# Final scatter of the expert outputs: zero-padded routing weights and full-tile matmuls that accumulate in PSUM

A Trainium2 kernel in raw Bass, reviewed for correctness before it was run.

## The reference

~~~python
import numpy as np
import jax
import jax.numpy as jnp
def _softmax(x, axis=-1):
    return jax.nn.softmax(x, axis=axis)
def _gelu(x):
    return jax.nn.gelu(x, approximate=True)
def _silu(x):
    return jax.nn.silu(x)
def _sigmoid(x):
    return jax.nn.sigmoid(x)
def _layernorm(x, axis=-1, eps=1e-05):
    m = jnp.mean(x, axis=axis, keepdims=True)
    v = jnp.var(x, axis=axis, keepdims=True)
    return (x - m) / jnp.sqrt(v + eps)
def _scatter_add(tgt, idx, src, axis=0):
    return tgt.at[idx].add(src)
def _segment_sum(src, seg, n):
    return jax.ops.segment_sum(src, seg, n)
kernel_name = 'mk_decoder_preln_d1_seqx_r2_550fe2'
def setup_inputs(seed: int=0):
    np.random.seed(seed)
    _w = jnp.asarray
    def _rec_inputs():
        import jax
        import jax.numpy as jnp
        _rk = jax.random.key(seed)
        x = -0.0002928 + 1 * jax.random.normal(jax.random.fold_in(_rk, 1), (16, 224, 512), jnp.float32)
        _lenS = 224 - jax.random.randint(jax.random.fold_in(_rk, 7), (16,), 0, max(1, 224 // 4) + 1, jnp.int32)
        _lenS2 = 750 - jax.random.randint(jax.random.fold_in(_rk, 8), (16,), 0, max(1, 750 // 4) + 1, jnp.int32)
        _ctx_512P = jax.random.normal(jax.random.fold_in(_rk, 11), (16, 16, 256), jnp.float32)
        _ctx_512c = jax.random.dirichlet(jax.random.fold_in(_rk, 511), 0.3 * jnp.ones((16,), jnp.float32), (16, 750))
        _ctx_512t = jnp.einsum('bsk,bkd->bsd', _ctx_512c, _ctx_512P)
        _ctx_512t = _ctx_512t * jax.lax.rsqrt(jnp.mean(jnp.square(_ctx_512t)) + 1e-12) * 0.953939
        ctx_512 = -0.000514642 + 1.00011 * (_ctx_512t + 0.3 * jax.random.normal(jax.random.fold_in(_rk, 611), (16, 750, 256), jnp.float32))
        return (x, ctx_512)
    x, ctx_512 = _rec_inputs()
    def _L0_attn_setup():
        import jax, jax.numpy as jnp
        import numpy as np
        D_MODEL = 512
        RANK = 128
        INIT_ALPHA = 0.5
        key = jax.random.key(seed)
        ks = jax.random.split(key, 12)
        D, R = (D_MODEL, RANK)
        s = 0.02
        return {'x': jax.random.normal(ks[0], (4, 1024, D), dtype=jnp.float32), 'Wq': jax.random.normal(ks[1], (D, D), dtype=jnp.float32) * s, 'Wk': jax.random.normal(ks[2], (D, D), dtype=jnp.float32) * s, 'Wo': jax.random.normal(ks[3], (D, D), dtype=jnp.float32) * s, 'U_b': jax.random.normal(ks[4], (D, R), dtype=jnp.float32) * s, 'V_b': jax.random.normal(ks[5], (D, R), dtype=jnp.float32) * s, 'W_b': jax.random.normal(ks[6], (D, R), dtype=jnp.float32) * s, 'bias_b': jnp.zeros((D,), dtype=jnp.float32), 'U_t': jax.random.normal(ks[7], (D, R), dtype=jnp.float32) * s, 'V_t': jax.random.normal(ks[8], (D, R), dtype=jnp.float32) * s, 'W_t': jax.random.normal(ks[9], (D, R), dtype=jnp.float32) * s, 'X_t': jax.random.normal(ks[10], (D, R), dtype=jnp.float32) * s, 'bias_t': jnp.zeros((D,), dtype=jnp.float32), 'alpha': jnp.asarray(INIT_ALPHA, dtype=jnp.float32)}
    _L0_attn_all = _L0_attn_setup()
    _L0_attn_in = {k: v for k, v in _L0_attn_all.items() if k in ('Wq', 'Wk', 'Wo', 'U_b', 'V_b', 'W_b', 'bias_b', 'U_t', 'V_t', 'W_t', 'X_t', 'bias_t', 'alpha')}
    del _L0_attn_all
    def _L0_xattn_setup():
        import jax, jax.numpy as jnp
        import numpy as np
        DIM = 512
        LATENT_DIM = 256
        NUM_HEADS = 16
        HEAD_DIM = DIM // NUM_HEADS
        SCALE = HEAD_DIM ** (-0.5)
        key = jax.random.key(seed)
        k1, k2, k3, k4, k5 = jax.random.split(key, 5)
        B, xN, zN = (2, 1024, 1024)
        x = jax.random.normal(k1, (B, xN, DIM), dtype=jnp.float32)
        z = jax.random.normal(k2, (B, zN, LATENT_DIM), dtype=jnp.float32)
        Wq = jax.random.normal(k3, (DIM, DIM), dtype=jnp.float32) * DIM ** (-0.5)
        Wkv = jax.random.normal(k4, (2 * DIM, LATENT_DIM), dtype=jnp.float32) * LATENT_DIM ** (-0.5)
        Wo = jax.random.normal(k5, (DIM, DIM), dtype=jnp.float32) * DIM ** (-0.5)
        return {'x': x, 'z': z, 'Wq': Wq, 'Wkv': Wkv, 'Wo': Wo}
    _L0_xattn_all = _L0_xattn_setup()
    _L0_xattn_in = {k: v for k, v in _L0_xattn_all.items() if k in ('Wq', 'Wkv', 'Wo')}
    del _L0_xattn_all
    def _L0_ffn_setup():
        import jax, jax.numpy as jnp
        import numpy as np
        B, S, D, E, H, K = (64, 1024, 512, 32, 2048, 8)
        key = jax.random.key(seed)
        k0, k1, k2, k3 = jax.random.split(key, 4)
        x = jax.random.normal(k0, (B, S, D), jnp.float32)
        gate_w = jax.random.normal(k1, (E, D), jnp.float32) * (1.0 / np.sqrt(D))
        gate_b = jnp.zeros((E,), jnp.float32)
        w1 = jax.random.normal(k2, (E, D + 1, H), jnp.float32) * (1.0 / np.sqrt(D + 1))
        w2 = jax.random.normal(k3, (E, H + 1, D), jnp.float32) * (1.0 / np.sqrt(H + 1))
        return {'x': x, 'gate_w': gate_w, 'gate_b': gate_b, 'w1': w1, 'w2': w2}
    _L0_ffn_all = _L0_ffn_setup()
    _L0_ffn_in = {k: v for k, v in _L0_ffn_all.items() if k in ('gate_w', 'gate_b', 'w1', 'w2')}
    del _L0_ffn_all
    return {'x': x, 'ctx_512': ctx_512, 'L0_attn_Wq': _L0_attn_in['Wq'], 'L0_attn_Wk': _L0_attn_in['Wk'], 'L0_attn_Wo': _L0_attn_in['Wo'], 'L0_attn_U_b': _L0_attn_in['U_b'], 'L0_attn_V_b': _L0_attn_in['V_b'], 'L0_attn_W_b': _L0_attn_in['W_b'], 'L0_attn_bias_b': _L0_attn_in['bias_b'], 'L0_attn_U_t': _L0_attn_in['U_t'], 'L0_attn_V_t': _L0_attn_in['V_t'], 'L0_attn_W_t': _L0_attn_in['W_t'], 'L0_attn_X_t': _L0_attn_in['X_t'], 'L0_attn_bias_t': _L0_attn_in['bias_t'], 'L0_attn_alpha': _L0_attn_in['alpha'], 'L0_xattn_Wq': _L0_xattn_in['Wq'], 'L0_xattn_Wkv': _L0_xattn_in['Wkv'], 'L0_xattn_Wo': _L0_xattn_in['Wo'], 'L0_ffn_gate_w': _L0_ffn_in['gate_w'], 'L0_ffn_gate_b': _L0_ffn_in['gate_b'], 'L0_ffn_w1': _L0_ffn_in['w1'], 'L0_ffn_w2': _L0_ffn_in['w2']}
def reference(x, ctx_512, L0_attn_Wq, L0_attn_Wk, L0_attn_Wo, L0_attn_U_b, L0_attn_V_b, L0_attn_W_b, L0_attn_bias_b, L0_attn_U_t, L0_attn_V_t, L0_attn_W_t, L0_attn_X_t, L0_attn_bias_t, L0_attn_alpha, L0_xattn_Wq, L0_xattn_Wkv, L0_xattn_Wo, L0_ffn_gate_w, L0_ffn_gate_b, L0_ffn_w1, L0_ffn_w2):
    import jax
    import jax.numpy as jnp
    def _L0_attn_ref(x, Wq, Wk, Wo, U_b, V_b, W_b, bias_b, U_t, V_t, W_t, X_t, bias_t, alpha):
        import jax, jax.numpy as jnp
        import numpy as np
        D_MODEL = 512
        RANK = 128
        INIT_ALPHA = 0.5
        B, T, D = x.shape
        Q = x @ Wq.T
        K = x @ Wk.T
        counts = jnp.arange(1, T + 1, dtype=x.dtype)[None, :, None]
        Z = jnp.cumsum(x, axis=1) / counts
        a_b = Q @ V_b
        c_b = jnp.cumsum(K @ W_b, axis=1)
        bil = a_b * c_b @ U_b.T
        a_t = Q @ V_t
        c_t = jnp.cumsum(K @ W_t, axis=1)
        z_t = Z @ X_t
        tri = a_t * z_t * c_t @ U_t.T
        out = (bil + alpha * tri) / counts + (bias_b + alpha * bias_t)
        return out @ Wo.T
    def _L0_xattn_ref(x, z, Wq, Wkv, Wo):
        import jax, jax.numpy as jnp
        import numpy as np
        DIM = 512
        LATENT_DIM = 256
        NUM_HEADS = 16
        HEAD_DIM = DIM // NUM_HEADS
        SCALE = HEAD_DIM ** (-0.5)
        B, xN, _ = x.shape
        _, zN, _ = z.shape
        Q = (x @ Wq.T).reshape(B, xN, NUM_HEADS, HEAD_DIM)
        KV = (z @ Wkv.T).reshape(B, zN, 2, NUM_HEADS, HEAD_DIM)
        K = KV[:, :, 0]
        V = KV[:, :, 1]
        attn = jnp.einsum('bqhd,bkhd->bhqk', Q, K) * SCALE
        attn = jax.nn.softmax(attn, axis=-1)
        O = jnp.einsum('bhqk,bkhd->bqhd', attn, V).reshape(B, xN, DIM)
        return O @ Wo.T
    def _L0_ffn_ref(x, gate_w, gate_b, w1, w2):
        import jax, jax.numpy as jnp
        import numpy as np
        B, S, D, E, H, K = (64, 1024, 512, 32, 2048, 8)
        b, s, d = x.shape
        logits = jnp.einsum('bsd,ed->bse', x, gate_w) + gate_b
        probs = jax.nn.softmax(logits, axis=-2)
        vals_t, idx_t = jax.lax.top_k(probs.transpose(0, 2, 1), K)
        vals = vals_t.transpose(0, 2, 1)
        idx = idx_t.transpose(0, 2, 1)
        flat_idx = idx.reshape(b, K * E)
        tok = jnp.take_along_axis(x, flat_idx[:, :, None], axis=1)
        tok = tok.reshape(b, K, E, d)
        merged = jnp.einsum('bked,bke->bed', tok, vals)
        ones = jnp.ones(merged.shape[:-1] + (1,), merged.dtype)
        h = jnp.einsum('bei,eih->beh', jnp.concatenate([merged, ones], -1), w1)
        h = jax.nn.gelu(h, approximate=False)
        o = jnp.einsum('bej,ejo->beo', jnp.concatenate([h, ones], -1), w2)
        out_tok = jnp.einsum('beo,bke->bkeo', o, vals).reshape(b, K * E, d)
        out = jnp.zeros_like(x).at[jnp.arange(b)[:, None], flat_idx].add(out_tok)
        return out
    x = x + _L0_attn_ref(_layernorm(x, axis=-1), L0_attn_Wq, L0_attn_Wk, L0_attn_Wo, L0_attn_U_b, L0_attn_V_b, L0_attn_W_b, L0_attn_bias_b, L0_attn_U_t, L0_attn_V_t, L0_attn_W_t, L0_attn_X_t, L0_attn_bias_t, L0_attn_alpha)
    x = x + _L0_xattn_ref(_layernorm(x, axis=-1), ctx_512, L0_xattn_Wq, L0_xattn_Wkv, L0_xattn_Wo)
    x = x + _L0_ffn_ref(_layernorm(x, axis=-1), L0_ffn_gate_w, L0_ffn_gate_b, L0_ffn_w1, L0_ffn_w2)
    return x
_drawn_inputs = setup_inputs
def setup_inputs(seed=0):
    import zlib
    import numpy as np
    out = dict(_drawn_inputs(seed))
    spreads = {'L0_attn_bias_b': (0.0, 0.8), 'L0_attn_bias_t': (0.0, 2.0), 'L0_ffn_gate_b': (0.0, 0.8)}
    factors = {'L0_attn_Wq': 8.0,
     'L0_attn_Wk': 8.0,
     'L0_attn_U_b': 8.0,
     'L0_attn_V_b': 8.0,
     'L0_attn_W_b': 8.0,
     'L0_attn_U_t': 8.0,
     'L0_attn_V_t': 8.0,
     'L0_attn_W_t': 8.0,
     'L0_attn_X_t': 8.0,
     'ctx_512': 4.086,
     'L0_xattn_Wq': 8.0,
     'L0_xattn_Wkv': 3.671,
     'L0_xattn_Wo': 3.692,
     'L0_ffn_gate_w': 8.0,
     'L0_ffn_w1': 8.0,
     'L0_ffn_w2': 8.0}
    for name, (base, spread) in spreads.items():
        noise = np.random.default_rng([zlib.crc32(name.encode()), seed]).standard_normal(out[name].shape)
        drawn = base * np.exp(spread * noise) if base else spread * noise
        out[name] = jnp.asarray(drawn.astype(out[name].dtype))
    for name, factor in factors.items():
        out[name] = (out[name] * factor).astype(out[name].dtype)
    return out
~~~

## The kernel before

This version passed the check below.

Parts that the change does not touch are left out, as marked.

~~~python
from contextlib import ExitStack
import concourse.bass as bass
from concourse import mybir
F32 = mybir.dt.float32
F32R = mybir.dt.float32r
ALU = mybir.AluOpType
ACT = mybir.ActivationFunctionType
AX = mybir.AxisListType
P = 128
BANK = 512
TOPK = 8
EPS = 1e-5
NEG = -3.0e38
TIMETABLE = (
    [(0, s, j) for s, j in ((1, "v4"), (2, "v5"), (3, "q3"), (4, "k3.0"), (5, "k3.1"), (6, "xt0"),
                            (7, "xt1"), (9, "pz"), (11, "out0"), (11, "out1"), (15, "pc"),
                            (15, "pa"))]
    + [(1, s, j) for s, j in ((4, "mix0"), (4, "mix1"), (5, "ct0"), (5, "ct1"), (5, "ct2"),
                              (7, "ct3"), (8, "yt0"), (9, "yt1"), (11, "q0"), (13, "k0.0"),
                              (13, "k0.1"))]
    + [(2, s, j) for s, j in ((0, "rt0"), (1, "rt1"), (3, "gate"), (8, "q1"), (10, "k1.0"),
                              (11, "k1.1"), (13, "wt0"), (14, "wt1"))]
# ... lines 23 to 25 left out
NEXT = {"xt0", "xt1", "pz", "pc", "pa", "mix0", "mix1", "yt0", "yt1", "ct0", "ct1", "ct2", "ct3",
        "q0", "k0.0", "k0.1", "q1", "k1.0", "k1.1", "q2", "k2.0", "k2.1", "v0", "v1", "v2", "v3"}
PAST = {"out0", "out1", "rt0", "rt1", "gate", "wt0", "wt1", "merge", "mt"}
ORDER = [j for _, _, j in TIMETABLE]
STEPS = 16
UNIT_AT = 1
PV_AT = {6: 0, 10: 1}
LAST_PV_AT = 1
SUM_AT = {6: 0, 10: 1, 14: 2}
TURN_AT = 11
ROWS_AT = 14
LATE_AT = 2
MAXIMA = ((3, 0, 3, 0, 0, 2, 2, 1, 2, 2, 1),
# ... lines 39 to 41 left out
def maxima_at(kt, s):
    done = sum(MAXIMA[kt][:s])
    return range(done, done + sum(MAXIMA[kt][s:s + 1]))
def build(nc, x, ctx_in, aWq, aWk, aWo, U_b, V_b, W_b, bias_b, U_t, V_t, W_t, X_t, bias_t, alpha,
          xWq, xWkv, xWo, gate_w, gate_b, w1, w2, out):
    B, T, D = x.shape
    _, S, DC = ctx_in.shape
    R = V_b.shape[1]
    E, _, H = w1.shape
    NH = 16
    HD = D // NH
    SCALE = float(HD) ** -0.5
    KD, KC = D // P, DC // P
    TT = T // 2
    SK = 125
    NK = S // SK
    SC = (0, 376, S)
    G = KD
    LAST = B - 1
    assert T == 224 and NK * SK == S and R == P and G == 4 and 4 * HD == P and E == 32
    PRO = ["xt0", "xt1", "pz", "pc", "pa", "ct0", "ct1", "ct2", "ct3", "mix0", "mix1", "v0", "v1",
           "yt0", "yt1", "q0", "k0.0", "k0.1", "q1", "k1.0", "k1.1", "q2", "k2.0", "k2.1", "v2", "v3"]
    assert set(PRO) == NEXT and PRO[-2:] == ORDER[-2:]
    SEQ = {"pro": PRO, "first": [j for j in ORDER if j not in PAST], "mid": ORDER,
           "last": [j for j in ORDER if j not in NEXT], "tail": [j for j in ORDER if j in PAST]}
    N_PRO, N_FIRST, N_MID = len(PRO), len(SEQ["first"]), len(ORDER)
    BASE = {"pro": 0, "first": N_PRO, "mid": N_PRO + N_FIRST - N_MID,
# ... lines 69 to 78 left out
    def before(job, kind, b):
# ... lines 80 to 88 left out
        return PRO[n - 2], b
    es = ExitStack()
    with es:
        def sem(name):
            return es.enter_context(nc.semaphore(name))
        def sb(stack, name, shape, dt=F32):
            return stack.enter_context(nc.sbuf_tensor(name, shape, dt))
        bank = [es.enter_context(nc.psum_tensor(f"bank{i}", [P, BANK], F32)) for i in range(8)]
        router = nc.dram_tensor("router", [B, E, T], F32).ap()
        o_rows = nc.dram_tensor("o_rows", [B, E, D], F32).ap()
        ident = sb(es, "ident", [P, P])
        merged_T = sb(es, "merged_T", [P, KD, E, B])
        b1_rows = sb(es, "b1_rows", [P, BANK])
        b1_loaded = sem("b1_loaded")
        SLOTS = 8
        D1, H1 = KD * P, H
        HC = H // BANK
        HT = BANK // P
        chunk_in = [sem(f"chunk_in{i}") for i in range(SLOTS)]
        ones = sb(es, "ones", [P, T])
        small = sb(es, "small", [P, 3, 2])
        halves, minus, eps_tile = small[:, 0, :], small[:, 1, :], small[:, 2, :]
        relay = sb(es, "relay", [1, 8])
        bias_row = sb(es, "bias_row", [TT, D])
        wo_T = sb(es, "wo_T", [P, KD, D])
        gate_T = sb(es, "gate_T", [P, KD, E])
        gate_bias = sb(es, "gate_bias", [E, 1])
        home = ExitStack()
        filled = [0]
        top = nc.sbuf_bytes_remaining
        def inside(name, rows, shape, dt=F32):
            n = 4
            for d in shape:
                n *= d
            filled[0] += -(-n // 32) * 32
            return sb(home, name, [rows] + shape, dt)
        def end_slot():
            rest = -filled[0] % (8 * H) // 4
# ... lines 127 to 154 left out
        with ExitStack() as st:
# ... lines 156 to 176 left out
            s_bias = sem("s_bias")
            def rows(w):
                return w.rearrange("(k p) n -> p k n", p=P)
            loads = [("xq", n_xq[:], rows(xWq)), ("ao", n_ao[:], rows(aWo)),
                     ("xo", n_xo[:], rows(xWo)), ("kv", n_kv[:], rows(xWkv)),
                     ("gate", n_gate[:], gate_w), ("aq", n_aq[:], rows(aWq)),
                     ("vb", vv[:, :, 0:R], rows(V_b)), ("vt", vv[:, :, R:2 * R], rows(V_t)),
                     ("ak", n_ak[:], rows(aWk)), ("wb", ww[:, :, 0:R], rows(W_b)),
                     ("wt", ww[:, :, R:2 * R], rows(W_t)), ("ub", uu[:, 0], rows(U_b)),
                     ("ut", uu[:, 1], rows(U_t)), ("xt", in_z[:], rows(X_t)),
                     ("gb", gate_bias[:], gate_b.rearrange("(p o) -> p o", o=1)),
                     ("bb", bcol[:, 0, :], bias_b.rearrange("(k p) -> p k", p=P)),
# ... lines 189 to 202 left out
            NF = len(flips)
            N_SETUP = NF + 1 + 2 * KD + 2 + 1 + 1
            with nc.Block() as block:
                @block.sync
                def _(sp):
# ... lines 208 to 214 left out
                    for name in ("gb", "xt"):
                        sp.wait_ge(loaded[name], 16)
                @block.gpsimd
                def _(pool):
                    nc.gpsimd.memset(ident[:], 0.0).then_inc(s_iz, 1)
                    pool.wait_ge(s_iz, 1)
                    nc.gpsimd.affine_select(out=ident[:], in_=ident[:], compare_op=ALU.not_equal,
                                            fill=1.0, base=0, pattern=[[-1, P]],
                                            channel_multiplier=1).then_inc(s_id, 1)
                    nc.gpsimd.memset(halves, -0.5)
                    nc.gpsimd.memset(minus, -1.0)
                    nc.gpsimd.memset(eps_tile, EPS)
                    nc.gpsimd.memset(relay[:], 0.0)
                @block.tensor
                def _(pe):
# ... lines 230 to 352 left out
        home.close()
        ring = sb(es, "ring", [P, SLOTS, 2 * H])
        lay = ExitStack()
        x1 = sb(lay, "x1", [TT, 2, D])
# ... lines 357 to 433 left out
        OUT = {"xt0": (xt_ready, 2, 0), "xt1": (xt_ready, 2, 1), "pz": (scanned, 3, 0),
# ... lines 435 to 476 left out
        with nc.Block() as block:
            @block.sync
            def _(sp):
# ... lines 480 to 514 left out
                def keep_weight(b):
                    sp.wait_ge(weight_ready, b + 1)
                    sp.dma_start(router[bass.ds(b, 1), :, :].rearrange("o e t -> e (o t)"),
                                 weight[0:E, :]).then_inc(router_stored, 16)
                def first_weights(slots):
# ... lines 520 to 568 left out
                sp.wait_ge(router_stored, 16 * B)
            @block.gpsimd
            def _(pool):
                def fill_constants():
                    pool.drain()
                    nc.gpsimd.memset(weight[:], 0.0).then_inc(constants, 1)
                    nc.gpsimd.memset(merged[:], 0.0).then_inc(constants, 1)
                    pool.wait_ge(constants, 2)
                    for i in range(G):
                        nc.gpsimd.memset(k_st[i][3 * HD:3 * HD + 2, :, :].bitcast(F32), 1.0
                                         ).then_inc(constants, 1)
                    pool.wait_ge(constants, 6)
                def root(which, n):
                    pool.drain()
                    pool.wait_ge(agg_done, n * 2 + 2)
                    nc.gpsimd.tensor_tensor(rstd[:, which, :], mean_var[:, which, :, 1],
                                            eps_tile[0:TT], ALU.add).then_inc(eps_done, 1)
                    nc.gpsimd.tensor_tensor(shift[:, which, :], mean_var[:, which, :, 0],
                                            minus[0:TT], ALU.mult).then_inc(eps_done, 1)
                    pool.wait_ge(eps_done, n * 3 + 2)
                    nc.gpsimd.tensor_tensor(rstd[:, which, :], rstd[:, which, :],
                                            halves[0:TT], ALU.pow).then_inc(eps_done, 1)
                    pool.wait_ge(eps_done, n * 3 + 3)
                    nc.gpsimd.tensor_tensor(shift[:, which, :], shift[:, which, :],
                                            rstd[:, which, :], ALU.mult).then_inc(rstd_done, 1)
                def bias(b):
                    pool.drain()
                    pool.wait_ge(xh_ready, b * 4 + 2)
                    nc.gpsimd.tensor_tensor(x_in[:], x_in[:],
                                            bias_row[:].unsqueeze(1).to_broadcast([TT, 2, D]),
                                            ALU.add).then_inc(x_bias_ready, 1)
                def keep(b):
                    pool.drain()
                    pool.wait_ge(x1_ready, b * 2 + 2)
                    if not (isint(b) and b == 0):
                        pool.wait_ge(x2_ready, b * 2)
                    nc.gpsimd.tensor_tensor(
                        x1_kept[:], x1[:], ones[0:TT, 0:1].unsqueeze(2).to_broadcast([TT, 2, D]),
                        ALU.mult).then_inc(x1_kept_ready, 1)
                def sum_keys(b, kt, c):
# ... lines 609 to 612 left out
                    if c == 0:
                        if not (isint(b) and b == 0 and kt == 0):
                            pool.wait_ge(den_done, b * 4 + kt)
                        nc.gpsimd.tensor_tensor(psum_keys[:], lo, hi, ALU.add
                                                ).then_inc(keys_summed, 1)
                        return
                    pool.wait_ge(keys_summed, (b * 4 + kt) * 3 + c)
                    nc.gpsimd.tensor_tensor(psum_keys[:], psum_keys[:], lo, ALU.add
                                            ).then_inc(pool_chain, 1)
                    pool.wait_ge(pool_chain, (b * 4 + kt) * 2 + c)
                    nc.gpsimd.tensor_tensor(psum_keys[:], psum_keys[:], hi, ALU.add
                                            ).then_inc(keys_summed, 1)
                def step(kind, b):
# ... lines 626 to 980 left out
            def _(pe):
# ... lines 982 to 1070 left out
                def scores(b, kt, n):
# ... lines 1072 to 1080 left out
                    nc.tensor.matmul(bank[2 + n % 3][0:TT, 0:SC[c + 1] - SC[c]],
                                     q_st[slot][0:3 * HD, j, t * TT:(t + 1) * TT],
                                     k_st[slot][0:3 * HD, j, chunk(c)],
                                     start=True, stop=True).then_inc(s_full1, 1)
                def turn_max(b, kt):
                    pe.wait_ge(q_max_ready, b * 4 + (kt + 1))
                    nc.tensor.transpose(bank[2][0:8, 0:TT], q_max[:], ident[0:TT, 0:TT]
                                        ).then_inc(s_full1, 1)
                def scores_T(b, kt, u):
                    c, j = u // 4, u % 4
                    slot = kt
                    if u == 0:
                        pe.wait_ge(max_stacked[slot], b * 32 + 32)
                        if isint(b) and b == 0:
                            pe.wait_ge(constants, 6)
                    if not (isint(b) and b == 0 and kt == 0 and u < 2):
                        pe.wait_ge(probs_ready, (b * 4 + kt) * 12 + (u - 1))
                    for kk in range(2):
                        k = 2 * c + kk
                        last = nc.tensor.matmul(bank[5 + u % 2][0:SK, kk * T:(kk + 1) * T],
                                                k_st[slot][:, j, k * SK:(k + 1) * SK],
                                                q_st[slot][:, j, :], start=True, stop=True)
                    last.then_inc(scores_ready, 1)
                def values(b, kt, c):
                    p = probs[(3 * kt + c) % 2]
                    if c == 0:
                        if not (isint(b) and b == 0 and kt == 0):
                            pe.wait_ge(o_ready, b * 4 + kt)
                    if kt == 0:
                        pe.wait_ge(v_ready, b * NK + 2 * (c + 1))
                    pe.wait_ge(probs_ready, (b * 4 + kt) * 12 + (4 * c + 4))
                    for kk in range(2):
                        for j in range(4):
                            col = kt * P + j * HD
                            last = nc.tensor.matmul(bank[7][j * HD:(j + 1) * HD, 0:T],
                                                    v[:, 2 * c + kk, col:col + HD],
                                                    p[:, j, kk * T:(kk + 1) * T],
                                                    start=(c == 0 and kk == 0),
                                                    stop=(c == 2 and kk == 1))
                    last.then_inc(pv_done, 1)
                def denominators(b, kt):
                    pe.wait_ge(keys_summed, (b * 4 + kt) * 3 + 3)
                    for j in range(4):
                        last = nc.tensor.matmul(bank[7][j * HD:(j + 1) * HD, T:2 * T],
                                                ones[0:SK, 0:HD], psum_keys[:, j, :],
                                                start=True, stop=True)
                    last.then_inc(den_done, 1)
                def last_values(kind, b, kt):
                    if kt:
                        values(b, kt - 1, 2)
                    elif kind != "first":
                        values(b - 1, G - 1, 2)
                def step(kind, b):
                    if kind in ("pro", "tail"):
                        if kind == "tail":
                            values(b - 1, G - 1, 2)
                            denominators(b - 1, G - 1)
                        for job in SEQ[kind]:
                            fill(job, kind, b)
                            if job == "k1.1":
                                for n in range(16):
                                    scores(0, 0, n)
                                turn_max(0, 0)
                        return
                    for kt in range(4):
                        nb, nk = (b, kt + 1) if kt < 3 else (b + 1, 0)
                        more = not (kt == 3 and kind == "last")
                        for s in range(STEPS):
                            if s == TURN_AT + 1 and more:
                                turn_max(nb, nk)
                            if s == LAST_PV_AT:
                                last_values(kind, b, kt)
                            if more:
                                for n in maxima_at(kt, s)[:1]:
                                    scores(nb, nk, n)
                            for job in jobs_at(kind, kt, s):
                                fill(job, kind, b)
                            if 0 <= s - UNIT_AT < 12:
                                scores_T(b, kt, s - UNIT_AT)
                            if more:
                                for n in maxima_at(kt, s)[1:]:
                                    scores(nb, nk, n)
                            if s == LATE_AT:
                                if kt:
                                    denominators(b, kt - 1)
                                elif kind != "first":
                                    denominators(b - 1, G - 1)
                            if s in PV_AT:
                                values(b, kt, PV_AT[s])
                batches(pe, step)
        lay.close()
        tok = sb(es, "tok", [P, 2, KD, 32])
        hid = sb(es, "hid", [P, 2, BANK])
        hid_T = sb(es, "hid_T", [P, 2, HT, P])
        b1_T = sb(es, "b1_T", [P, HT, HC, E])
        b2_row = sb(es, "b2_row", [B, 2, D])
        adder = sb(es, "adder", [P, 32])
        o_sb = sb(es, "o_sb", [P, 2, D])
        o_fin = sb(es, "o_fin", [B, 2, D])
        RW = 4
        GB = B // RW
        o_in = sb(es, "o_in", [P, GB, D])
        picks = sb(es, "picks", [P, GB, T])
        b1_flipped = sem("b1_flipped")
        b1_ready = sem("b1_ready")
        cleared = sem("cleared")
        adder_ready = sem("adder_ready")
        b2_loaded = [sem(f"b2_loaded{i}") for i in range(2)]
        tok_ready = sem("tok_ready")
        h_full = sem("h_full")
        h_out = sem("h_out")
        ht_full = sem("ht_full")
        ht_biased = sem("ht_biased")
        ht_ready = sem("ht_ready")
        o_full = sem("o_full")
        o_copied = sem("o_copied")
        o_summed = sem("o_summed")
        o_out = sem("o_out")
        o_stored = sem("o_stored")
        picks_loaded = sem("picks_loaded")
        o_loaded = sem("o_loaded")
        fin_loaded = [sem(f"fin_loaded{g}") for g in range(GB)]
        scat_full = sem("scat_full")
        fin_ready = sem("fin_ready")
        fin_stored = sem("fin_stored")
        NT = B * T // P
        PER = 2 * H // D
        rows_out = out.rearrange("b t d -> (b t) d").rearrange("(k p) d -> p k d", p=P)
        def fin(k):
            return ring[:, k // PER, k % PER * D:(k % PER + 1) * D]
        CYCLE = RW * T // P
        TURN = [0, 2, 4, 6, 1, 3, 5]
        def drained(k):
            return k // CYCLE * CYCLE + TURN.index(k % CYCLE) + 1
        def tile_at(n):
            return n // CYCLE * CYCLE + TURN[n % CYCLE]
        with nc.Block() as block:
            @block.sync
            def _(sp):
                def weights(i, e2, first, qs=range(4)):
                    e = i * 2 + e2
                    for q in qs if not first else ():
                        slot = e2 * 4 + q
                        if q < 2:
                            sp.wait_ge(h_full, i * 2 + (e2 - 1))
                        else:
                            sp.wait_ge(o_full, i * 2 + (e2 - 1))
                        load_chunk(sp, e, q, slot)
                    if 3 not in qs:
                        return
                    if not first:
                        sp.wait_ge(o_out, i * 2 + (e2 - 1))
                    sp.dma_start(b2_row[:, e2, :],
                                 w2[bass.ds(e, 1), H1, :].to_broadcast([B, D])
                                 ).then_inc(b2_loaded[e2], 16)
                weights(0, 0, True)
                weights(0, 1, True)
                sp.dma_start(picks[:], router.rearrange("(g r) e t -> (r e) g t", r=RW)
                             ).then_inc(picks_loaded, 16)
                with sp.Fori(1, E // 2 - 1) as i:
                    weights(i, 0, False)
                    weights(i, 1, False)
                end = E // 2 - 1
                weights(end, 0, False)
                weights(end, 1, False, (0, 1))
                def read_back(r, e0, e1):
                    sp.dma_start(o_in[r * E + e0:r * E + e1, :, :],
                                 o_rows.rearrange("(g r) e n -> r e g n", r=RW)[r, e0:e1, :, :]
                                 ).then_inc(o_loaded, 16)
                sp.wait_ge(o_stored, 16 * (E - 4))
                for r in range(RW):
                    read_back(r, 0, E // 2)
                for g in range(-(-NT // PER)):
                    sp.wait_ge(h_full if g < 2 else o_full, E - 1)
                    n = min(PER, NT - g * PER)
                    sp.dma_start(ring[:, g, 0:n * D].rearrange("p (k d) -> p k d", d=D),
                                 rows_out[:, g * PER:g * PER + n, :]).then_inc(fin_loaded[g], 16)
                weights(end, 1, False, (2, 3))
                sp.wait_ge(o_stored, 16 * (E - 1))
                for r in range(RW):
                    read_back(r, E // 2, E - 1)
                sp.wait_ge(o_out, E)
                for g in range(GB):
                    sp.dma_start(o_in[E - 1:P:E, g, :], o_fin[g * RW:(g + 1) * RW, 1, :]
                                 ).then_inc(o_loaded, 16)
            @block.gpsimd
            def _(pool):
                nc.gpsimd.memset(tok[:], 0.0).then_inc(cleared, 1)
                def keep_rows(i, e2):
                    e = i * 2 + e2
                    pool.wait_ge(o_out, i * 2 + (e2 + 1))
                    pool.dma_start(o_rows[:, bass.ds(e, 1), :].rearrange("b o n -> b (o n)"),
                                   o_fin[:, e2, :]).then_inc(o_stored, 16)
                with pool.Fori(0, E // 2 - 1) as i:
                    keep_rows(i, 0)
                    keep_rows(i, 1)
                keep_rows(E // 2 - 1, 0)
                pool.wait_ge(o_stored, 16 * (E - 1))
            @block.scalar
            def _(act):
                def hidden(i, e2, first):
                    e = i * 2 + e2
                    act.wait_ge(h_full, e + 1)
                    if not first:
                        act.wait_ge(ht_full, e - 1)
                    nc.scalar.copy(hid[:, e2, :], bank[e2][:]).then_inc(h_out, 1)
                    act.wait_ge(ht_biased, e + 1)
                    if not first:
                        act.wait_ge(o_full, e - 1)
                    nc.scalar.activation(hid_T[:, e2].rearrange("p t m -> p (t m)"),
                                         bank[2 + e2][:], ACT.Gelu).then_inc(ht_ready, 1)
                    act.wait_ge(o_full, e + 1)
                    if not first:
                        act.wait_ge(o_summed, e - 1)
                    nc.scalar.copy(o_sb[:, e2, :], bank[5 + e2][:]).then_inc(o_copied, 1)
                hidden(0, 0, True)
                hidden(0, 1, True)
                with act.Fori(1, E // 2) as i:
                    hidden(i, 0, False)
                    hidden(i, 1, False)
                for n in range(NT):
                    k = tile_at(n)
                    act.wait_ge(fin_ready, n + 1)
                    act.dma_start(rows_out[:, k, :], fin(k)).then_inc(fin_stored, 16)
                act.wait_ge(fin_stored, 16 * NT)
            @block.vector
            def _(dve):
                for c in range(HC):
                    part = slice(c * 32, (c + 1) * 32)
                    nc.vector.tensor_copy(adder[part, :], ident[part, part]
                                          ).then_inc(adder_ready, 1)
                dve.wait_ge(b1_flipped, 1)
                nc.vector.tensor_copy(b1_T[:].rearrange("p t c e -> p (t c e)"), bank[4][:]
                                      ).then_inc(b1_ready, 1)
                dve.wait_ge(cleared, 1)
                def take(i, e2, first):
                    e = i * 2 + e2
                    if not first:
                        dve.wait_ge(h_full, e - 1)
                    nc.vector.tensor_copy(tok[:, e2, :, 0:B],
                                          merged_T[:, :, bass.ds(e, 1), :].rearrange(
                                              "p k o b -> p (k o) b")).then_inc(tok_ready, 1)
                def add_biases(i, e2, first):
                    e = i * 2 + e2
                    dve.wait_ge(ht_full, e + 1)
                    if first and e2 == 0:
                        dve.wait_ge(b1_ready, 1)
                    for t in range(HT):
                        ps = bank[2 + e2][:, t * P:(t + 1) * P].rearrange("p (c m) -> p c m", c=HC)
                        last = nc.vector.tensor_tensor(
                            ps, ps, b1_T[:, t, :, bass.ds(e, 1)].to_broadcast([P, HC, 32]),
                            ALU.add)
                    last.then_inc(ht_biased, 1)
                def row_out(i, e2, first):
                    e = i * 2 + e2
                    dve.wait_ge(o_summed, e + 1)
                    dve.wait_ge(b2_loaded[e2], i * 16 + 16)
                    if not first:
                        dve.wait_ge(o_stored, e * 16)
                    nc.vector.tensor_tensor(o_fin[:, e2, :], bank[7][0:B, :], b2_row[:, e2, :],
                                            ALU.add).then_inc(o_out, 1)
                take(0, 0, True)
                add_biases(0, 0, True)
                take(0, 1, True)
                row_out(0, 0, True)
                add_biases(0, 1, True)
                with dve.Fori(1, E // 2) as i:
                    take(i, 0, False)
                    row_out(i - 1, 1, False)
                    add_biases(i, 0, False)
                    take(i, 1, False)
                    row_out(i, 0, False)
                    add_biases(i, 1, False)
                row_out(E // 2 - 1, 1, False)
                for n in range(NT):
                    k = tile_at(n)
                    dve.wait_ge(fin_loaded[k // PER], 16)
                    dve.wait_ge(scat_full, n + 1)
                    nc.vector.tensor_tensor(fin(k), fin(k), bank[k % 8][:], ALU.add
                                            ).then_inc(fin_ready, 1)
            @block.tensor
            def _(pe):
                pe.wait_ge(b1_loaded, 16 * HC)
                for t in range(HT):
                    last = nc.tensor.transpose(bank[4][:, t * P:(t + 1) * P],
                                               b1_rows[:].rearrange("e (p t) -> e t p", t=HT)[:, t, :],
                                               ident[:])
                last.then_inc(b1_flipped, 1)
                pe.wait_ge(adder_ready, HC)
                def sum_parts(i, e2, first):
                    e = i * 2 + e2
                    pe.wait_ge(o_copied, e + 1)
                    if not first:
                        pe.wait_ge(o_out, e)
                    nc.tensor.matmul(bank[7][0:32, :], adder[:], o_sb[:, e2, :],
                                     start=True, stop=True).then_inc(o_summed, 1)
                def expert(i, e2, first):
                    e = i * 2 + e2
                    pe.wait_ge(tok_ready, e + 1)
                    if not first:
                        pe.wait_ge(h_out, e - 1)
                    for kd in range(KD):
                        slot = e2 * 4 + kd // 2
                        if kd % 2 == 0:
                            pe.wait_ge(chunk_in[slot], i * 16 + 16)
                        for c in range(HC):
                            col = (kd % 2) * H + c * BANK
                            last = nc.tensor.matmul(bank[e2][c * 32:(c + 1) * 32, :],
                                                    tok[:, e2, kd, :],
                                                    ring[:, slot, col:col + BANK],
                                                    start=(kd == 0), stop=(kd == KD - 1))
                    last.then_inc(h_full, 1)
                    if e2 == 1:
                        sum_parts(i, 0, first)
                    elif not first:
                        sum_parts(i - 1, 1, False)
                    pe.wait_ge(h_out, e + 1)
                    if not first:
                        pe.wait_ge(ht_ready, e - 1)
                    for t in range(HT):
                        last = nc.tensor.transpose(
                            bank[2 + e2][:, t * P:(t + 1) * P],
                            hid[:, e2, :].rearrange("m (p t) -> m t p", t=HT)[:, t, :], ident[:])
                    last.then_inc(ht_full, 1)
                    pe.wait_ge(ht_ready, e + 1)
                    if not first:
                        pe.wait_ge(o_copied, e - 1)
                    for q in (2, 3):
                        pe.wait_ge(chunk_in[e2 * 4 + q], i * 16 + 16)
                    for t in range(HT):
                        for c in range(HC):
                            slot = e2 * 4 + 2 + c // 2
                            col = (c % 2 * HT + t) * D
                            last = nc.tensor.matmul(bank[5 + e2][c * 32:(c + 1) * 32, :],
                                                    hid_T[:, e2, t, c * 32:(c + 1) * 32],
                                                    ring[:, slot, col:col + D],
                                                    start=(t == 0), stop=(t == HT - 1))
                    last.then_inc(o_full, 1)
                expert(0, 0, True)
                expert(0, 1, True)
                with pe.Fori(1, E // 2) as i:
                    expert(i, 0, False)
                    expert(i, 1, False)
                sum_parts(E // 2 - 1, 1, False)
                pe.wait_ge(picks_loaded, 16)
                pe.wait_ge(o_loaded, 16 * (2 * RW + GB))
                def scatter(k, r, first, parts, new, done):
                    k += cycle * CYCLE
                    if new and k >= 8:
                        pe.wait_ge(fin_ready, drained(k - 8))
                    rows = slice(r * E, (r + 1) * E)
                    for at, n in parts:
                        last = nc.tensor.matmul(bank[k % 8][at:at + n, :],
                                                picks[rows, cycle, first:first + n],
                                                o_in[rows, cycle, :], start=True, stop=True)
                        first += n
                    if done:
                        last.then_inc(scat_full, 1)
                for cycle in range(GB):
                    scatter(0, 0, 0, [(0, 128)], True, True)
                    scatter(1, 1, 0, [(96, 32)], True, False)
                    scatter(3, 2, 0, [(64, 64)], True, False)
                    scatter(5, 3, 0, [(32, 32), (64, 64)], True, False)
                    scatter(2, 1, 32, [(0, 128)], True, True)
                    scatter(4, 2, 64, [(0, 128)], True, True)
                    scatter(6, 3, 96, [(0, 128)], True, True)
                    scatter(1, 0, 128, [(0, 64), (64, 32)], False, True)
                    scatter(3, 1, 160, [(0, 64)], False, True)
                    scatter(5, 2, 192, [(0, 32)], False, True)
_INS = ["x", "ctx_512", "L0_attn_Wq", "L0_attn_Wk", "L0_attn_Wo", "L0_attn_U_b", "L0_attn_V_b",
        "L0_attn_W_b", "L0_attn_bias_b", "L0_attn_U_t", "L0_attn_V_t", "L0_attn_W_t",
        "L0_attn_X_t", "L0_attn_bias_t", "L0_attn_alpha", "L0_xattn_Wq", "L0_xattn_Wkv",
        "L0_xattn_Wo", "L0_ffn_gate_w", "L0_ffn_gate_b", "L0_ffn_w1", "L0_ffn_w2"]
def kernel(**inputs):
    import numpy as _np
    import concourse.bacc as _bacc
    from concourse.bass_utils import run_bass_kernel_spmd as _run
    nc = _bacc.Bacc("TRN2", target_bir_lowering=False, num_devices=1)
    arrays, args = {}, []
    for name in _INS:
        a = _np.ascontiguousarray(inputs[name])
        if a.ndim == 0:
            a = a.reshape(1)
        arrays[f"in_{name}"] = a
        args.append(nc.dram_tensor(f"in_{name}", a.shape, mybir.dt.from_np(a.dtype),
                                   kind="ExternalInput").ap())
    args.append(nc.dram_tensor("out_0", inputs["x"].shape, F32, kind="ExternalOutput").ap())
    build(nc, *args)
    r = _run(nc, [arrays], core_ids=[0])
    return r.results[0]["out_0"]
~~~

## The change

The last stage adds the routed expert outputs back to the token rows, 128 rows at a time, although a batch has 224 rows and so straddles tiles. The change stores each batch's routing weights in a wider `picks` row, led and trailed by zeros, so that every tile and batch pair is one 128-column matmul at a fixed offset. A tile shared by two batches becomes a two-matmul accumulation group in one bank, instead of several matmuls on partition slices. This cuts the matmuls per cycle of four batches from 12 to 10.

~~~diff
--- before.py
+++ after.py
@@ -1179,9 +1179,10 @@
         o_fin = sb(es, "o_fin", [B, 2, D])
         RW = 4
         GB = B // RW
         o_in = sb(es, "o_in", [P, GB, D])
-        picks = sb(es, "picks", [P, GB, T])
+        LEAD = [r * T % P for r in range(RW)]
+        picks = sb(es, "picks", [P, GB, LEAD[1] + T + 64])
         b1_flipped = sem("b1_flipped")
         b1_ready = sem("b1_ready")
         cleared = sem("cleared")
         adder_ready = sem("adder_ready")
@@ -1234,10 +1235,13 @@
                                  w2[bass.ds(e, 1), H1, :].to_broadcast([B, D])
                                  ).then_inc(b2_loaded[e2], 16)
                 weights(0, 0, True)
                 weights(0, 1, True)
-                sp.dma_start(picks[:], router.rearrange("(g r) e t -> (r e) g t", r=RW)
-                             ).then_inc(picks_loaded, 16)
+                sp.wait_ge(cleared, 2)
+                for r in range(RW):
+                    sp.dma_start(picks[r * E:(r + 1) * E, :, LEAD[r]:LEAD[r] + T],
+                                 router.rearrange("(g r) e t -> r e g t", r=RW)[r]
+                                 ).then_inc(picks_loaded, 16)
                 with sp.Fori(1, E // 2 - 1) as i:
                     weights(i, 0, False)
                     weights(i, 1, False)
                 end = E // 2 - 1
@@ -1265,8 +1269,9 @@
                                  ).then_inc(o_loaded, 16)
             @block.gpsimd
             def _(pool):
                 nc.gpsimd.memset(tok[:], 0.0).then_inc(cleared, 1)
+                nc.gpsimd.memset(picks[:], 0.0).then_inc(cleared, 1)
                 def keep_rows(i, e2):
                     e = i * 2 + e2
                     pool.wait_ge(o_out, i * 2 + (e2 + 1))
                     pool.dma_start(o_rows[:, bass.ds(e, 1), :].rearrange("b o n -> b (o n)"),
@@ -1421,33 +1426,31 @@
                 with pe.Fori(1, E // 2) as i:
                     expert(i, 0, False)
                     expert(i, 1, False)
                 sum_parts(E // 2 - 1, 1, False)
-                pe.wait_ge(picks_loaded, 16)
+                pe.wait_ge(picks_loaded, 16 * RW)
                 pe.wait_ge(o_loaded, 16 * (2 * RW + GB))
-                def scatter(k, r, first, parts, new, done):
-                    k += cycle * CYCLE
-                    if new and k >= 8:
-                        pe.wait_ge(fin_ready, drained(k - 8))
+                def scatter(k, r, first, last):
+                    if first and cycle * CYCLE + k >= 8:
+                        pe.wait_ge(fin_ready, drained(cycle * CYCLE + k - 8))
                     rows = slice(r * E, (r + 1) * E)
-                    for at, n in parts:
-                        last = nc.tensor.matmul(bank[k % 8][at:at + n, :],
-                                                picks[rows, cycle, first:first + n],
-                                                o_in[rows, cycle, :], start=True, stop=True)
-                        first += n
-                    if done:
-                        last.then_inc(scat_full, 1)
+                    at = LEAD[r] + k * P - r * T
+                    mm = nc.tensor.matmul(bank[(cycle * CYCLE + k) % 8][:],
+                                          picks[rows, cycle, at:at + P], o_in[rows, cycle, :],
+                                          start=first, stop=last)
+                    if last:
+                        mm.then_inc(scat_full, 1)
                 for cycle in range(GB):
-                    scatter(0, 0, 0, [(0, 128)], True, True)
-                    scatter(1, 1, 0, [(96, 32)], True, False)
-                    scatter(3, 2, 0, [(64, 64)], True, False)
-                    scatter(5, 3, 0, [(32, 32), (64, 64)], True, False)
-                    scatter(2, 1, 32, [(0, 128)], True, True)
-                    scatter(4, 2, 64, [(0, 128)], True, True)
-                    scatter(6, 3, 96, [(0, 128)], True, True)
-                    scatter(1, 0, 128, [(0, 64), (64, 32)], False, True)
-                    scatter(3, 1, 160, [(0, 64)], False, True)
-                    scatter(5, 2, 192, [(0, 32)], False, True)
+                    scatter(0, 0, True, True)
+                    scatter(1, 1, True, False)
+                    scatter(3, 2, True, False)
+                    scatter(5, 3, True, False)
+                    scatter(2, 1, True, True)
+                    scatter(4, 2, True, True)
+                    scatter(6, 3, True, True)
+                    scatter(1, 0, False, True)
+                    scatter(3, 1, False, True)
+                    scatter(5, 2, False, True)
 _INS = ["x", "ctx_512", "L0_attn_Wq", "L0_attn_Wk", "L0_attn_Wo", "L0_attn_U_b", "L0_attn_V_b",
         "L0_attn_W_b", "L0_attn_bias_b", "L0_attn_U_t", "L0_attn_V_t", "L0_attn_W_t",
         "L0_attn_X_t", "L0_attn_bias_t", "L0_attn_alpha", "L0_xattn_Wq", "L0_xattn_Wkv",
         "L0_xattn_Wo", "L0_ffn_gate_w", "L0_ffn_gate_b", "L0_ffn_w1", "L0_ffn_w2"]
~~~

## The check

The check is the build for the chip, then a run in the instruction-level simulator with its race detector on. The run must end, and the outputs must be finite and agree with the reference within bounds. The ways it can end:

A. it passes
B. a data race: two accesses to the same memory (SBUF, PSUM or DRAM) that nothing orders, a PSUM bank conflict among them
C. a semaphore race: a wait that different increments can meet, or an increment or clear that is not ordered with a wait and can change what the wait sees
D. deadlock or hang: instructions wait on each other for ever, whether the build finds the cycle, the simulator stops, or the run times out
E. NaN or inf turns up in an output or on the way
F. wrong values: finite, but they differ from the reference by more than the check allows
G. a read of memory that was never written or still holds another tile's data, or an access out of bounds
H. the build refuses the kernel: no space, an operand or instruction that the hardware rules do not allow, or a check of the builder such as low-precision accumulation
I. the chip stops the program with an error

## The review, before the run

**Offsets and bounds of `picks`.** With T = 224 and P = 128, `LEAD` is [0, 96, 64, 32] and the row width is 96 + 224 + 64 = 384. The offset is `at = LEAD[r] + k * P - r * T`.
- At offset 0: (0,0), (1,1), (3,2), (5,3).
- At offset 128: (2,1), (4,2), (6,3), (1,0).
- At offset 256: (3,1), (5,2). The furthest read ends at 384, exactly the width.

Data lies at `LEAD[r]` to `LEAD[r] + 224`.
- Tile 1 takes tokens 0–31 of batch 1 on rows 96–127 and tokens 128–223 of batch 0 on rows 0–95.
- Tile 3 takes 64 tokens of batch 2 on rows 64–127 and tokens 160–223 of batch 1 on rows 0–63.
- Tile 5 takes 96 tokens of batch 3 on rows 32–127 and tokens 192–223 of batch 2 on rows 0–31.

The remaining columns of each window are zeros, so every row gets exactly one contribution.

**Uninitialised reads.** `nc.gpsimd.memset(picks[:], 0.0)` covers all partitions and columns before the four loads, so no pad column is unwritten. The `o_in` rows are the same finite rows as before, and zero times them adds zero.

**Memset against loads.** SP issues the loads after `sp.wait_ge(cleared, 2)`, which needs both memsets. The memsets open the Pool block and wait on nothing, so SP cannot be stuck there. The four loads write disjoint partition ranges. PE waits `16 * RW` = 64, the full total, so DMA completion order does not matter.

**`cleared` now has two increments.** DVE still has `dve.wait_ge(cleared, 1)` to protect `tok`. The two increments come from consecutive Pool memsets with no wait between them. An instruction completes only when all eight cores finish, and each core takes instructions in order, so the `tok` increment comes first. Waits on a running count while one engine runs ahead already pass elsewhere (`scat_full`, `fin_ready`). However, `fill_constants` does put a Pool wait between its groups of increments. This is the place that deserves the least trust.

**PSUM groups.** Tiles 1, 3 and 5 stay open across other matmuls, but the seven tiles of a cycle occupy seven different banks modulo 8. No other `start=True` can therefore clear an open group's bits. Both matmuls of a group write the full [128, 512] bank, so the second accumulates on every element. The Trainium skill's PSUM page requires the first matmul to carry the start flag and the rest not to. `start=first, stop=last` does that.

**Row tiles sharing a bank.** The two matmuls of a shared tile use different 32-row groups. The skill warns against simultaneous writes from different row tiles into one bank and quadrant. (1,1) and (1,0) have (2,1) between them, which needs the row group of (1,1). The other pairs likewise have a matmul on the first one's row group between them, so they are well separated in PE order.

**Bank reuse against DVE.** The wait on `drained(cycle * CYCLE + k - 8)` still stands before the first write to each reused bank. For example, K = 8 waits for 1, K = 10 for 2 and K = 9 for 5. The last-matmul order 0, 2, 4, 6, 1, 3, 5 equals `TURN`, with seven `scat_full` increments per cycle and 28 in all, matching `NT`. In cycle 0, the banks' earlier readers are covered by the existing expert-phase waits and by `o_loaded`.

**Operands and space.** K = 32 with M = 128 at partition 96 was already used by (6,3). `picks` grows by 2560 bytes per partition. The ring is 128 KiB, the visible constants about 22 KiB and the last phase about 37 KiB, below the roughly 208 KiB usable. Allocations in omitted lines leave a small doubt.

**DMA shapes.** The source `[r]` of `r e g t` is [32, 4, 224], matching the destination. The last dimension is contiguous on both sides.

**Numerics.** These are the same fp32 products plus exact zeros.

Chances: A 82, B 4, C 6, D 1, E 1, F 2, G 1, H 2, I 1.

Forecast: A

## The result

The version failed with a data race.

~~~text
PsumBankConflict: PSUM bank conflict (core 0): PE WRITE(bank1) and the earlier PE WRITE(bank1) both use PSUM bank 1, partitions 0-31, and nothing orders them: the earlier instruction is PE instruction #7704 and engine PE is only synchronized with PE instructions through #7702. PSUM collision: two Tensor Engine matmuls from different row tiles (stationary operands at SBUF partitions 32 and 0, tiling mode 32x128) write the same PSUM bank quadrant (partitions 0-127 and 0-127) without ordering. The PE array runs different row tiles of one tiling mode concurrently; on trn2 this is NRT error 1004 (PSUM_COLLISION) at 4 or more fp32 columns per matmul and silently wrong sums at 1-2 columns. Order the two with a semaphore wait, or put them on different banks. (neuron-cc's scheduler fences such pairs, in a pass concourse does not run; Tile serializes the accesses to each PSUM bank.)
Prior Instruction I-6443 :  PE Matmult out=[dt.float32@bank1_set:[[512, 128], [1, 512]]] in=[dt.float32@o_in_set+65536:[[2048, 32], [1, 512]], dt.float32@picks_set+49152:[[1536, 32], [1, 128]]] start_tensor_calc=True stop_tensor_calc=False tile_size=(32, 128) tile_position=(32, 0) 
Current Instruction I-6449 :  PE Matmult out=[dt.float32@bank1_set:[[512, 128], [1, 512]]] in=[dt.float32@o_in_set:[[2048, 32], [1, 512]], dt.float32@picks_set+128:[[1536, 32], [1, 128]]] start_tensor_calc=False stop_tensor_calc=True tile_size=(32, 128) tile_position=(0, 0)  update:S[scat_full]++1
~~~

## The repair

A later version passed the same check. Against the failing version:

~~~diff
--- before.py
+++ after.py
@@ -1195,18 +1195,19 @@
         ht_ready = sem("ht_ready")
         o_full = sem("o_full")
         o_copied = sem("o_copied")
         o_summed = sem("o_summed")
         o_out = sem("o_out")
         o_stored = sem("o_stored")
         picks_loaded = sem("picks_loaded")
         o_loaded = sem("o_loaded")
         fin_loaded = [sem(f"fin_loaded{g}") for g in range(GB)]
+        scat_begun = sem("scat_begun")
         scat_full = sem("scat_full")
         fin_ready = sem("fin_ready")
         fin_stored = sem("fin_stored")
         NT = B * T // P
         PER = 2 * H // D
         rows_out = out.rearrange("b t d -> (b t) d").rearrange("(k p) d -> p k d", p=P)
         def fin(k):
             return ring[:, k // PER, k % PER * D:(k % PER + 1) * D]
         CYCLE = RW * T // P
@@ -1426,25 +1427,26 @@
                 with pe.Fori(1, E // 2) as i:
                     expert(i, 0, False)
                     expert(i, 1, False)
                 sum_parts(E // 2 - 1, 1, False)
                 pe.wait_ge(picks_loaded, 16 * RW)
                 pe.wait_ge(o_loaded, 16 * (2 * RW + GB))
                 def scatter(k, r, first, last):
                     if first and cycle * CYCLE + k >= 8:
                         pe.wait_ge(fin_ready, drained(cycle * CYCLE + k - 8))
+                    if not first:
+                        pe.wait_ge(scat_begun, cycle * 3 + (k + 1) // 2)
                     rows = slice(r * E, (r + 1) * E)
                     at = LEAD[r] + k * P - r * T
                     mm = nc.tensor.matmul(bank[(cycle * CYCLE + k) % 8][:],
                                           picks[rows, cycle, at:at + P], o_in[rows, cycle, :],
                                           start=first, stop=last)
-                    if last:
-                        mm.then_inc(scat_full, 1)
+                    mm.then_inc(scat_full if last else scat_begun, 1)
                 for cycle in range(GB):
                     scatter(0, 0, True, True)
                     scatter(1, 1, True, False)
                     scatter(3, 2, True, False)
                     scatter(5, 3, True, False)
                     scatter(2, 1, True, True)
                     scatter(4, 2, True, True)
                     scatter(6, 3, True, True)
                     scatter(1, 0, False, True)
~~~

## Which parts matter

Each of these was run through the same check:

- only the part of the repair at lines 1204 to 1204 (from `scat_full = sem("scat_full")`) of the failing version: failed with a data race, as before
- the repair without its part at lines 1435 to 1435 (from `rows = slice(r * E, (r + 1) * E)`) of the failing version: failed with a data race, as before
- the repair without its part at lines 1440 to 1441 (from `if last:`) of the failing version: deadlocked ("DeadlockException: Deadlock detected! / simulate(): machine quiescent with 41 timeline(s) still parked — deadlock: /   core 0 I-5944: parked on SemWait { wait: SyncWait { sync_type: semaphore, id: 220, ant_name: Some("fin_ready"), wait_mode: sem_ge_imm, wait_value: Some(5), wait_reg: None }, receive_overhead_ns: 4 }")

## Why

**The fault.** Three tiles of each cycle take two matmuls: tile 1 from (1,1) and (1,0), tile 3 from (3,2) and (3,1), tile 5 from (5,3) and (5,2). In the new `scatter` both matmuls of a pair write `bank[(cycle * CYCLE + k) % 8][:]`, which is all 128 partitions. Their operands come from different batches, so `rows = slice(r * E, (r + 1) * E)` puts them on different 32-row tiles of the PE array. No semaphore wait holds the second until the first is done.

The old code had the same pairs but cut them by output partition. Tile 1 took `scatter(1, 1, 0, [(96, 32)], True, False)` and `scatter(1, 0, 128, [(0, 64), (64, 32)], False, True)`, that is partitions 96–127 and 0–95. Tile 3 split at 64 and tile 5 at 32. No 32-partition quadrant of a bank had two row tiles writing it unordered. Padding `picks` made the outputs overlap in every quadrant.

**The message.** The printed operands identify the pair.
- The earlier instruction reads `picks_set+49152`. A `picks` row holds 4 × 384 = 1536 elements, and 32 × 1536 = 49152, so this is partition 32, column 0, cycle 0: (1,1), the opener.
- The later one reads `picks_set+128`: partition 0, column 128, cycle 0. That is (1,0), the closer, and it carries the `scat_full` increment.

The second comes six steps after the first in PE program order, with five matmuls and no wait between them. The guard `if first and cycle * CYCLE + k >= 8` is false throughout cycle 0. The checker does not accept PE program order across row tiles as ordering. It knows PE synchronized with itself only through #7702, while the opener is #7704.

**The repair.** `mm.then_inc(scat_full if last else scat_begun, 1)` gives each opener an increment at completion. `pe.wait_ge(scat_begun, cycle * 3 + (k + 1) // 2)` holds each closer. Openers are issued in the order 1, 3, 5, three per cycle, and `(k + 1) // 2` gives 1, 2, 3, so each closer waits for its own opener. This is a cure: the closer is not issued until the opener has completed.

The runs of parts agree.
- The `scat_begun` declaration alone still races.
- The repair without the wait still races.
- The repair without the changed increment deadlocks. In PE code order the first closer, (1,0), comes after four complete tiles: 0, 2, 4 and 6. It parks on `scat_begun` at 1, which nothing raises any more. Its matmul carries the fifth `scat_full`, which DVE awaits, so `fin_ready` stops at 4. The printed wait for 5 fits ACT's loop at n = 4. PE's own wait for 5, before K = 9, stands later in code than the parked closer.

The declaration, the wait and the increment are therefore one mechanism. `LEAD`, the padded loads, the memset and the second `cleared` increment stay unchanged in the version that passed, so none of them had to change.

**Not settled.** The tool printed one conflict. That the pairs on tiles 3 and 5 would also be refused follows from the code but was not run alone. The numerical result of the failing version was never seen.

## On a chip

The Trainium skill's page "PSUM — Partial Sum Buffer" reports that two TensorE writes from different row tiles into one bank and quadrant at the same time raise error 1004 at 4 or more fp32 columns, and these matmuls write 512. Whether this pair would overlap in time is not shown: five matmuls lie between, one of them, (2,1), on the opener's row tile, and the same page says matmuls start and complete in program order. The hazard is real in kind, but harm at this spacing is unproven.

## The review in hindsight

The review found the right hazard and even stated the rule, then closed it with "so they are well separated in PE order". That took distance for ordering. The step before it, "(2,1) between them, which needs the row group of (1,1)", shows a conflict that holds back (2,1). (1,0) runs on row group 0, whose last user in the cycle was (0,0), so its own row group gives it no reason to wait for (1,1); what remains is PE program order, which the check does not accept here.

The code showed this before any run. In cycle 0 no `pe.wait_ge` executes between `scatter(1, 1, True, False)` and `scatter(1, 0, False, True)`. The removed slices, `[(96, 32)]` against `[(0, 64), (64, 32)]`, showed that the old version kept the row tiles in separate quadrants, a property the review never compared with the new full-bank output.

The least trust went to the `cleared` count, which the passing version keeps unchanged. B received 4 of 100.

## What to carry to other kernels

When matmuls on fewer than 128 contraction rows accumulate into one PSUM bank, note each one's row tile, given by the operands' start partition, and the quadrants it writes. Two different row tiles of one tiling mode that write one bank and quadrant need a semaphore wait or an explicit drain that orders the second after the first one's completion; program order with other matmuls between them did not satisfy the check. When a change replaces partition slices by full-bank outputs, ask whether the slices were what kept the row tiles apart.
